# A change to a kernel

A Trainium2 kernel in raw Bass. Each change is traced through the code before it is run; then its result is given, and at the end why.

## The inputs

From the reference program:

~~~python
kernel_name = 'mk_gnn_preln_d4_gnn_r8_60ff62'
~~~

The reference program's inputs, by name, type and shape:

~~~text
x: float32 [6250, 160]
src: int32 [100000]
dst: int32 [100000]
edge_attr_10: float32 [100000, 10]
edge_attr_16: float32 [100000, 16]
edge_attr_3: float32 [100000, 3]
edge_attr_4: float32 [100000, 4]
edge_attr_64: float32 [100000, 64]
edge_attr_8: float32 [100000, 8]
node_vec1: float32 [6250, 1]
node_vec1_n2: float32 [6250, 1]
node_vec1_n3: float32 [6250, 1]
L0_gnn_Wfc1: float32 [16, 64]
L0_gnn_Wfc2: float32 [64, 192]
L0_gnn_Wsc0: float32 [64, 64]
L0_gnn_Wsc1: float32 [32, 32]
L0_gnn_Wl1_0: float32 [64, 64]
L0_gnn_Wl1_1: float32 [32, 32]
L0_gnn_Wl2_s: float32 [96, 64]
L0_gnn_Wl2_v: float32 [96, 32]
L0_gnn_Wa: float32 [96, 1]
L1_gnn_Ws_sc_a: float32 [64, 64]
L1_gnn_Wv_sc_a: float32 [32, 32]
L1_gnn_Ws_sc_c: float32 [64, 64]
L1_gnn_Wv_sc_c: float32 [32, 32]
L1_gnn_Ws_l1_a: float32 [64, 64]
L1_gnn_Wv_l1_a: float32 [32, 32]
L1_gnn_Ws_l1_c: float32 [64, 64]
L1_gnn_Wv_l1_c: float32 [32, 32]
L1_gnn_W_fc1: float32 [10, 100]
L1_gnn_W_fc2: float32 [100, 192]
L1_gnn_Ws_l2_a: float32 [96, 96]
L1_gnn_Wv_l2_a: float32 [96, 96]
L1_gnn_Ws_l2_c: float32 [96, 96]
L1_gnn_Wv_l2_c: float32 [96, 96]
L1_gnn_Ws_l3: float32 [96, 64]
L1_gnn_Wv_l3: float32 [96, 32]
L2_gnn_W_skip0: float32 [64, 96]
L2_gnn_W_skip1: float32 [32, 32]
L2_gnn_W_nl0: float32 [64, 64]
L2_gnn_W_nl1: float32 [32, 32]
L2_gnn_W_fc1: float32 [64, 64]
L2_gnn_W_fc2: float32 [64, 224]
L2_gnn_W_out_s: float32 [96, 96]
L2_gnn_W_out_v: float32 [128, 32]
L3_gnn_Wsc0: float32 [64, 64]
L3_gnn_Wsc1: float32 [32, 32]
L3_gnn_Wl1_0: float32 [64, 64]
L3_gnn_Wl1_1: float32 [32, 32]
L3_gnn_Wfc1: float32 [8, 64]
L3_gnn_Wfc2: float32 [64, 64]
L3_gnn_Wfc3: float32 [64, 192]
L3_gnn_Wl2_s: float32 [96, 64]
L3_gnn_Wl2_v: float32 [96, 32]
L3_gnn_Wa: float32 [96, 1]
~~~

## The kernel

This version passes the check below. Parts that the changes do not touch are left out, as marked.

~~~python
from contextlib import ExitStack
import concourse.bass as bass
from concourse import mybir
ALU = mybir.AluOpType
ACT = mybir.ActivationFunctionType
F32 = mybir.dt.float32
I32 = mybir.dt.int32
I16 = mybir.dt.int16
AX_X = mybir.AxisListType.X
N, E, D = 6250, 100000, 160
S, V = 64, 32
P = 128
NT = -(-N // P)
# ... lines 14 to 16 left out
REST = P * EM
NLAST = E - REST - P
# ... lines 19 to 25 stand in the diff
OFF_BUCKET = 64 * P
HC = 4
RING = 4
ROUNDS = EC // (RING * HC)
# ... lines 30 to 33 left out
SLOT_OPS = 11
ROW_D = dict(w=40, a16=0, a10=16, a8=26, sh=34, dl=38, idx=39)
ROW_S = dict(w=71, a64=0, sh=64, dl=69, idx=70)
LAYERS = [
    dict(aw=385, xw=450, col=ROW_D["a16"], by_act=1, wn=192, rows=ROW_D, nout=161),
    dict(aw=384, xw=450, col=ROW_D["a10"], by_act=1, wn=192, rows=ROW_D, nout=320),
    dict(aw=480, xw=544, col=ROW_S["a64"], by_act=3, wn=224, rows=ROW_S, nout=192),
    dict(aw=384, xw=450, col=ROW_D["a8"], by_act=2, wn=192, rows=ROW_D, nout=161),
]
VM0, COUNT, CROSS = 96, 384, 384
PAIR_STEP = ROW_D["w"]
PAIR_ROWS = PAIR_STEP + ROW_D["sh"]
NC_IDENT, NC_TRI, NC_IOTA, NC_ONES, NC_BUCKET, NC_STEP = 0, 128, 256, 384, 512, 512 + NT
# ... lines 47 to 58 left out
def gnn_kernel(nc, A, out):
    with ExitStack() as ctx:
        sem = lambda name: ctx.enter_context(nc.semaphore(name))
        rows_d = nc.dram_tensor("rows_by_dst", (SLOTS, ROW_D["w"]), F32).ap()
        rows_s = nc.dram_tensor("rows_by_src", (SLOTS, ROW_S["w"]), F32).ap()
        table = nc.dram_tensor("node_table", (NT * P, D), F32).ap()
# ... lines 65 to 68 left out
        top = [0]
        def cut(*shape):
            n = 1
            for s in shape:
                n *= s
            off = top[0]
            top[0] += n
            assert top[0] <= TOTAL, (top[0], TOTAL)
            v = arena[:, off:off + n]
            if len(shape) == 2:
                v = v.rearrange("p (a b) -> p a b", b=shape[1])
            elif len(shape) == 3:
                v = v.rearrange("p (a b c) -> p a b c", b=shape[1], c=shape[2])
            elif len(shape) == 4:
                v = v.rearrange("p (a b c d) -> p a b c d", b=shape[1], c=shape[2], d=shape[3])
            return v
        const = cut(NCONST)
        ident = const[:, NC_IDENT:NC_IDENT + P]
        tri = const[:, NC_TRI:NC_TRI + P]
        iota = const[:, NC_IOTA:NC_IOTA + P]
# ... lines 89 to 117 left out
        top[0] = work_base
        vec_sq, vec_norm = cut(EC, 3), cut(3, EC)
        top[0] = work_base
# ... lines 121 to 124 left out
        top[0] = TOTAL - keep
# ... lines 126 to 129 left out
        for L, c in enumerate(LAYERS):
# ... lines 131 to 133 left out
            b["agg"] = cut(NT, c["aw"])
            b["w1"] = {0: lambda: cut(128), 1: lambda: cut(2, 100), 2: lambda: cut(64), 3: lambda: cut(128)}[L]()
            b["w2"] = cut(c["wn"] if L == 1 else 2 * c["wn"])
            if L == 3:
                b["wmid"] = cut(128)
# ... lines 139 to 141 left out
            b["om"] = cut(3, c["nout"])
            if L == 2:
# ... lines 144 to 163 stand in the diff
            b["hTv"] = [cut(P) for _ in range(2)]
            b["u"] = [cut(352) for _ in range(2)]
            b["utmp"] = [cut(320) for _ in range(2)]
            b["sk"] = [cut(192) for _ in range(2)]
            b["scal"] = [cut(8) for _ in range(2)]
            top[0] = rings
            b["_pad"] = cut(2 * D + 4 * P + 2 * 352 + 2 * 320 + 2 * 192 + 16)
            b["aggS"] = [cut(c["aw"]) for _ in range(2)]
            if L == 2:
                b["aTA"] = [cut(P) for _ in range(2)]
            b["aTB"] = [cut(4, P) for _ in range(2)]
# ... lines 175 to 180 stand in the diff
                assert top[0] <= KEPT
                top[0] = rings + 2 * D + 4 * P + 2 * 352 + 2 * 320 + 2 * 192 + 16
                st16, st10, st8, st4 = ([cut(CC, w) for _ in range(2)] for w in (16, 10, 8, 4))
                pay_d = [cut(CC, ROW_D["w"]) for _ in range(2)]
                adr = [cut(CC).bitcast(I32) for _ in range(2)]
                pay_rest = cut(2, ROW_D["w"])
                assert top[0] <= rings + 8000
            B.append(b)
        B[2]["ws"] = arena[:, B[2]["agg_off"] + 20000:B[2]["agg_off"] + 21280].rearrange("p (a b) -> p a b", b=640)
        bank = ctx.enter_context(nc.psum_tensor("bank", [P, 8, 512], F32))
# ... lines 191 to 196 stand in the diff
        x_in = sem("x_in")
        weights_in = sem("weights_in")
# ... lines 199 to 216 left out
        rows_in = [sem(f"rows_in{i}") for i in range(4)]
        gath_in = [sem(f"gath_in{i}") for i in range(4)]
        prod_free = sem("prod_free")
        turned, turned_sb, hidden1, hidden1_sb, hidden2, hidden_sb = (
            sem(n) for n in ("turned", "turned_sb", "hidden1", "hidden1_sb", "hidden2", "hidden_sb"))
        e_scaled, dot_step = sem("e_scaled"), sem("dot_step")
        w_ready, first_products, copies_done, x_ready = sem("w_ready"), sem("first_products"), sem("copies_done"), sem("x_ready")
# ... lines 224 to 247 left out
        def weight_loads(L):
# ... lines 249 to 287 left out
            if L == 0:
                for g in range(2):
                    at = PAIR_STEP * g + c["col"]
                    r.append((b["w1"][at:at + 16, 64 * g:64 * g + 64], A["L0_gnn_Wfc1"]))
                    r.append((hi[64 * g:64 * g + 64, 192:384], A["L0_gnn_Wfc2"]))
            if L == 1:
                for g in range(2):
                    at = PAIR_STEP * g + c["col"]
# ... lines 296 to 301 left out
            if L == 3:
                for g in range(2):
                    at = PAIR_STEP * g + c["col"]
# ... lines 305 to 310 left out
        def first_round(L, part):
            at = 0
            for l in range(L + 1):
                for name, n in (("pre", IN_PRE[l - 1] if l else 0), ("edges", IN_EDGES[l] if l < 2 else 0),
# ... lines 315 to 317 left out
                    at += n
        def stage_of(L, k):
            return 4 * L + k - 1
        tile_at = lambda t: bass.ds(X0 + t * D, D)
        x_tile = lambda t: arena[:, tile_at(t)]
        def agg_tile(L, t):
            return arena[:, bass.ds(B[L]["agg_off"] + t * LAYERS[L]["aw"], LAYERS[L]["aw"])]
        def out_count(upto, s):
            tiles = NT - NT // 2 if s == 0 else NT // 2
            return sum(16 * tiles * (2 if L == 2 else 1) for L in range(upto))
# ... lines 328 to 334 stand in the diff
        mask_off = sq_off + NT
        ln_rstd_off = mask_off + 2 * NT + 3 * NT
        ln_bias_off = ln_rstd_off + NT
        def arena_col(off, t):
            return arena[:, off + t:off + t + 1] if isinstance(t, int) else arena[:, bass.ds(t + off, 1)]
        @block.sync
        def _(sp):
# ... lines 342 to 352 left out
            for name, at, w in (("edge_attr_16", ROW_D["a16"], 16), ("edge_attr_10", ROW_D["a10"], 10),
                                ("edge_attr_8", ROW_D["a8"], 8), ("edge_attr_4", ROW_D["sh"], 4)):
                sp.dma_start(pay_rest[:, 0, at:at + w], A[name][REST:REST + P, :]).then_inc(rest_in, 16)
                sp.dma_start(pay_rest[0:NLAST, 1, at:at + w], A[name][REST + P:E, :]).then_inc(rest_in, 16)
# ... lines 357 to 386 left out
            def load_payload(r, s):
# ... lines 388 to 390 left out
                col = r * (RING * HC) + HC * s
# ... lines 392 to 402 left out
            for L, c in enumerate(LAYERS):
# ... lines 404 to 415 left out
                def store(t, s, k):
                    sp.wait_ge(u_ready, k + 2)
                    sp.dma_start(table[bass.ds(t * P, P), :], b["u"][s][:, 0:D]).then_inc(table_out[s], 16)
                    if L == 2:
                        sp.dma_start(skip_dram[bass.ds(t * P, P), :], b["u"][s][:, 160:352]).then_inc(table_out[s], 16)
# ... lines 421 to 443 left out
                if L == 0:
                    sp.wait_ge(prefilled_s, 16 * -(-(SLOTS * ROW_S["w"] // P) // 2048))
                stage(sp, stage_of(L, 2))
                R = rows_s if L == 2 else rows_d
                w = c["rows"]["w"]
                per_quad = R.rearrange("(q p u) w -> p q (u w)", p=P, u=4)
                def load(q, s, k):
                    sp.wait_ge(x_ready, k)
                    sp.wait_ge(copies_done, k)
                    sp.dma_start(b["rows"][s].rearrange("p a b -> p (a b)"), per_quad[:, q, :] if isinstance(q, int) else
# ... lines 454 to 460 stand in the diff
                if moving:
                    load_iteration(0, first_round(L, "edges"))
                    with sp.Fori(1, moving) as i:
# ... lines 464 to 471 stand in the diff
                if L == 2:
                    def fetch(t, s, k):
                        if k is not None:
                            sp.wait_ge(o_y, k)
                        sp.dma_start(b["sk"][s], skip_dram[bass.ds(t * P, P), :]).then_inc(skip_in[s], 16)
# ... lines 477 to 488 left out
        def _(pool):
# ... lines 490 to 492 left out
            def scatter_rows(i, s):
                pool.wait_ge(payload_ready, i * 2 + (s + 1))
                pool.sem_inc(pool_steps, 1)
                for j in range(CC):
                    pool.indirect_dma_start(
                        out=rows_d, out_offset=bass.IndirectOffsetOnAxis(ap=adr[s][:, j:j + 1], axis=0),
                        in_=pay_d[s][:, j, :], in_offset=None).then_inc(scattered[s], 16)
            def scatter_rest():
                pool.wait_ge(rest_in, 16 * 8)
                pool.sem_inc(pool_steps, 1)
                pool.wait_ge(rest_ready, 1)
                pool.sem_inc(pool_steps, 1)
# ... lines 505 to 508 left out
            def send(s, j, r):
                last = isinstance(r, int) and r == ROUNDS - 1 and s == RING - 1
                if last and j > 1:
                    return
                n = (P, NLAST)[j] if last else P
                if j == 0:
                    pool.wait_ge(payload_in[s], r * 32 + (48 if last else 32))
                    pool.sem_inc(pool_steps, 1)
                w = ROW_S["w"]
                pool.indirect_dma_start(
                    out=rows_s, out_offset=bass.IndirectOffsetOnAxis(ap=pay_s[s].bitcast(I32)[0:n, j, w:w + 1], axis=0),
                    in_=pay_s[s][0:n, j, 0:w], in_offset=None).then_inc(sent[s], 16)
# ... lines 521 to 530 left out
            for L, c in enumerate(LAYERS):
                b = B[L]
                first = [b["w1"], b["w2"]] + ([b["wmid"]] if L == 3 else []) + [b["ws"], b["pv"], b["oa"], b["om"]] + ([b["oc"]] if L == 2 else [])
# ... lines 534 to 537 left out
                if L == 0:
                    pool.wait_ge(prefilled_d, 16 * -(-(SLOTS * ROW_D["w"] // P) // 2048))
                    pool.sem_inc(pool_steps, 1)
# ... lines 541 to 547 left out
                else:
# ... lines 549 to 553 left out
                        send_rounds(first_round(L, "pre"), IN_PRE[L - 1])
                    if L == 2:
# ... lines 556 to 586 stand in the diff
                if L == 2:
                    def take(t, s, k):
# ... lines 589 to 596 left out
        def _(act):
            act.wait_ge(const_in, 16)
            def load_chunk(k, s):
                for name, st in (("edge_attr_16", st16), ("edge_attr_10", st10), ("edge_attr_8", st8), ("edge_attr_4", st4)):
                    w = A[name].shape[1]
                    act.dma_start(st[s].rearrange("p c w -> p (c w)"),
                                  A[name][0:REST, :].rearrange("(p c) w -> p (c w)", c=EM)[:, bass.ds(k * (CC * w), CC * w)]).then_inc(stage_in[s], 16)
            def fill(i, s, more=True):
                k = i * 2 + s
                cols = bass.ds(k * CC, CC)
# ... lines 607 to 618 left out
                act.activation(pay_[:, :, r["sh"]:r["sh"] + 4], st4[s], ACT.Copy).then_inc(payload_ready, 1)
# ... lines 620 to 631 left out
            for L, c in enumerate(LAYERS):
# ... lines 633 to 650 left out
                def normed(t, s, k):
                    act.wait_ge(hT_ready, k)
                    act.activation(b["h"][s], x_tile(t), ACT.Relu, bias=arena_col(ln_bias_off, t),
                                   scale=arena_col(ln_rstd_off, t)).then_inc(h_ready, 1)
                def second(t, s, k):
                    act.wait_ge(f_ready, k)
                    act.activation(b["utmp"][s], bank[:, f_bank(L, s) + 1, 0:320], ACT.Copy, scale=arena_col(nv_off + NT, t)).then_inc(f_tmp, 1)
                NB = NT * L
                if L == 0:
# ... lines 660 to 662 left out
                    act.activation(pay_rest[:, :, r["dl"]:r["dl"] + 1], low_d[:, EM:EM + 2].rearrange("p (c o) -> p c o", o=1), ACT.Copy).then_inc(rest_ready, 1)
# ... lines 664 to 683 left out
                    for t in range(NT - 3, NT):
                        second(t, t % 2, NB + t + 1)
# ... lines 686 to 752 stand in the diff
                    act.activation(b["aggS"][s], agg_tile(L, t), ACT.Copy, scale=arena_col(recip_off, t) if L == 0 else 1.0).then_inc(agg_st, 1)
                def after(t, s, k):
                    if L == 1:
                        act.wait_ge(o_ready, k)
                        act.activation(b["utmp"][s][:, 0:160], bank[:, 4 + s, 160:320], ACT.Copy, scale=arena_col(mask_off + NT, t)).then_inc(o_tmp, 1)
# ... lines 758 to 780 left out
        def _(pe):
            pe.sem_inc(hT_ready, 2)
            pe.sem_inc(agg_T, 2)
# ... lines 784 to 789 left out
            for L, c in enumerate(LAYERS):
# ... lines 791 to 803 left out
                def turn_h(s, k):
                    pe.wait_ge(h_ready, k)
                    pe.transpose(bank[0:96, s, P:2 * P], b["h"][s][:, 64:160], ident)
                    pe.transpose(bank[0:64, s, 0:P], b["h"][s][:, 0:64], ident).then_inc(hT_ready, 1)
# ... lines 808 to 828 left out
                        turn_h(1 - s, i * 2 + (NB + s + 2))
                        mix(s, i * 2 + (NB + s + 1), i * 2 + (NB + s + 1))
# ... lines 831 to 908 stand in the diff
                    a = b["aggS"][s]
                    if L == 2:
                        pe.transpose(bank[0:96, 2 * s, 0:P], a[:, CROSS:CROSS + 96], ident)
                    for v in range(4):
                        ins = pe.transpose(bank[0:96, 2 * s + 1, P * v:P * (v + 1)], a[:, 96 * v:96 * v + 96], ident)
# ... lines 914 to 941 left out
        def _(dve):
            step = Count(dve_step)
# ... lines 944 to 951 stand in the diff
            dve.sem_inc(node_x, 2)
            dve.memset(idx_d[:, EM:ES], OFF_BUCKET).then_inc(off_set, 1)
# ... lines 954 to 962 left out
            for o, (idx, addr, low, landed) in enumerate(((idx_d, addr_d, low_d, idx_in), (idx_s, addr_s, low_s, idx_s_in))):
# ... lines 964 to 971 left out
                def count(k, buf):
                    dve.tensor_scalar(buf[:, 0:EC], bucket[:, 0:EC], bval(k), 0.0, ALU.is_equal, ALU.add,
                                      accum_out=totals[:, bass.ds(k, 1)]).then_inc(dve_step, 1)
# ... lines 975 to 1000 left out
                def chunk_slots(k, s):
                    cols, at = bass.ds(k * CC, CC), lambda n: k * SLOT_OPS + n + 1
# ... lines 1003 to 1051 left out
            half = (NT + 1) // 2
# ... lines 1053 to 1060 left out
            for L, c in enumerate(LAYERS):
                b = B[L]
                xw, wn = c["xw"], c["wn"]
# ... lines 1064 to 1139 left out
                def finish(t, s, k, kout, ks):
# ... lines 1141 to 1144 left out
                    if L == 1:
                        dve.wait_ge(f_tmp, ks)
                        dve.scalar_tensor_tensor(out=u[:, 0:320], in0=f[:, 0:320], scalar=arena_col(nv_off, t), in1=b["utmp"][s],
                                                 op0=ALU.mult, op1=ALU.add).then_inc(u_ready, 1)
                    elif L == 2:
                        dve.tensor_copy(u[:, 0:352], f[:, 0:352]).then_inc(u_ready, 1)
                    else:
                        dve.tensor_scalar(u[:, 0:320], f[:, 0:320], arena_col(nv_off, t), None, ALU.mult).then_inc(u_ready, 1)
                    if L != 2:
                        dve.wait_ge(u_ready, k + 2)
                        dve.tensor_tensor(x_tile(t), x_tile(t), u[:, 160:320], ALU.add)
# ... lines 1156 to 1160 left out
                with dve.Fori(0, NT // 2 - 1) as i:
                    for s in range(2):
                        evacuate(1 - s, i * 2 + (NB + s + 4))
# ... lines 1164 to 1185 stand in the diff
                    dve.wait_ge(w_ready, k)
                    w1e0 = X[:, :, xw - 64:xw]
                    dve.tensor_tensor(w1e0, W[:, :, 64:128], G[:, :, 0:64], ALU.mult).then_inc(first_products, 1)
                    dve.wait_ge(dot_step, k * 2 - 1)
                    ins = dve.tensor_reduce(dot, esh.rearrange("p g m v -> p g v m"), AX_X, ALU.add)
                    dve.wait_ge(e_scaled, k)
                    if L == 2:
                        ins = dve.tensor_tensor(b["cC"][s], cA, cB, ALU.subtract)
                    ins.then_inc(dot_step, 1)
                    Xv = by_m(X[:, :, VM0:VM0 + 288])
                    dve.tensor_tensor(X[:, :, 0:64], W[:, :, 0:64], E0[:, :, 0:64], ALU.mult)
                    dve.tensor_tensor(Xv[:, :, :, 64:96], w_m(128), by_m(E0[:, :, 64:160]), ALU.mult)
                    dve.wait_ge(dot_step, k * 2)
                    ins = dve.tensor_tensor(X[:, :, 64:96], W[:, :, 160:192], dot, ALU.mult)
# ... lines 1200 to 1230 stand in the diff
                if L == 0:
                    counts = b["agg"][:, :, COUNT]
# ... lines 1233 to 1240 left out
                def result(t, s, k, ks, kk, k_skip):
# ... lines 1242 to 1244 left out
                    if L in (0, 3):
                        sc = b["scal"][s][:, 0:1]
                        dve.tensor_scalar(sc, o[:, 0:1], arena_col(sq_off, t), None, ALU.mult).then_inc(dve_step, 1)
                        dve.wait_ge(dve_step, ks)
                        dve.scalar_tensor_tensor(out=xt, in0=o[:, 1:161], scalar=sc, in1=xt, op0=ALU.mult, op1=ALU.add).then_inc(node_x, 1)
                    if L == 1:
                        dve.wait_ge(o_tmp, kk)
                        dve.scalar_tensor_tensor(out=u[:, 0:160], in0=o[:, 0:160], scalar=arena_col(mask_off, t), in1=b["utmp"][s][:, 0:160],
                                                 op0=ALU.mult, op1=ALU.add).then_inc(dve_step, 1)
                        dve.wait_ge(dve_step, ks)
                        dve.tensor_tensor(xt, xt, u[:, 0:160], ALU.add).then_inc(node_x, 1)
                    if L == 2:
                        dve.wait_ge(skip_in[s], k_skip)
                        dve.tensor_tensor(u[:, 0:192], o[:, 0:192], b["sk"][s], ALU.add).then_inc(o_y, 1)
# ... lines 1259 to 1261 left out
                        dve.tensor_tensor(u[:, 256:352].rearrange("p (v m) -> p v m", m=3), u[:, 96:192].rearrange("p (v m) -> p v m", m=3),
                                          gt[:, 64:96].unsqueeze(2).to_broadcast([P, 32, 3]), ALU.mult).then_inc(dve_step, 1)
                        dve.wait_ge(dve_step, ks)
                        dve.tensor_tensor(xt, xt, u[:, 192:352], ALU.add).then_inc(node_x, 1)
# ... lines 1266 to 1290 left out
~~~

## The check

Each version is built for the chip and then run in the instruction-level simulator with its race detector on. The run must end, and the outputs must be finite and agree with the reference within bounds. A version can fail by a data race, a semaphore race, a deadlock, NaN or inf, wrong values, a read of memory that it has not written, or a refusal by the build. The simulator fills memory that was never written with NaN and refuses most reads of bytes that still belong to an earlier tile.

## Change 1, to the kernel above

~~~diff
--- before.py
+++ after.py
@@ -19,7 +19,7 @@
 PAIRS = -(-((E + NT * 255) // 256) // 8) * 8
 QUADS = PAIRS // 2
 ITERS = PAIRS // 8
-SLOTS = (QUADS + 2) * 512
+SLOTS = (QUADS + 3) * 512
 CC = 30
 CHUNKS = EM // CC
 ES = (CHUNKS + 1) * CC
@@ -144,20 +144,21 @@
                 b["oc"] = cut(c["nout"])
             rings = top[0]
             b["rows"] = [cut(4, c["rows"]["w"]) for _ in range(4)]
-            b["gath"] = [cut(2, D) for _ in range(4)]
-            b["X"] = [cut(2, c["xw"]) for _ in range(2)]
-            b["S"] = [cut(2, P) for _ in range(2)]
-            b["esh"] = [cut(2, 3, V) for _ in range(2)]
-            b["dot"] = [cut(2, V) for _ in range(2)]
+            b["gath"] = [cut(4, D) for _ in range(4)]
+            b["X"] = [cut(4, c["xw"]) for _ in range(2)]
+            b["S"] = [cut(4, P) for _ in range(2)]
+            b["esh"] = [cut(4, 3, V) for _ in range(2)]
+            b["dot"] = [cut(4, V) for _ in range(2)]
             if L == 2:
-                b["cA"], b["cB"] = ([cut(2, 3, V) for _ in range(4)] for _ in range(2))
-                b["cC"] = [cut(2, 3, V) for _ in range(2)]
+                b["cA"], b["cB"] = ([cut(4, 3, V) for _ in range(2)] for _ in range(2))
+                b["cC"] = [cut(4, 3, V) for _ in range(2)]
             else:
-                b["E0"] = [cut(2, D) for _ in range(4)]
+                b["E0"] = [cut(4, D) for _ in range(2)]
             b["tT"] = [cut(4 if L == 2 else 2, P) for _ in range(2)]
             b["hT"] = [cut(4 if L == 1 else 2, P) for _ in range(2)]
             if L == 3:
                 b["h1T"] = [cut(2, P) for _ in range(2)]
+            rings_end = top[0]
             top[0] = rings
             b["h"] = [cut(D) for _ in range(2)]
             b["hTs"] = [cut(P) for _ in range(2)]
@@ -175,6 +176,7 @@
             if L in (0, 1, 3):
                 top[0] = max(top[0], rings + 8000)
             b["ws"] = cut(2, 640) if L != 2 else None
+            top[0] = max(top[0], rings_end)
             assert L > 1 or top[0] <= KEPT
             if L == 0:
                 addr_d, low_d, idx_s = cut(ES).bitcast(I32), cut(ES), cut(ES).bitcast(I32)
@@ -191,6 +193,18 @@
         onehot_p = bank[:, 2:5, :].rearrange("p a b -> p (a b)")[:, 0:NT * (CC + 1)].rearrange("p (k c) -> p k c", c=CC + 1)
         bucket_p = bank[:, 5, 0:NT]
         f_bank = lambda L, s: 6 + s if L == 0 else 4 + 2 * s
+        flat_bank = bank.rearrange("p a b -> p (a b)")
+        HALVES = 768
+        def halves(at):
+            return flat_bank[:, at:at + 2 * HALVES].rearrange("p (a w) -> p a w", w=HALVES)[:, :, 0:256]
+        def w_bank(s):
+            return flat_bank[:, 256 * s:256 * s + 4 * HALVES].rearrange("p (u w) -> p u w", w=HALVES)
+        def turn_bank(u, n=1):
+            at = 512 + HALVES * (u // 2) + P * (u % 2)
+            return flat_bank[:, at:at + P * n]
+        def hidden_bank(u, n=1):
+            at = 2048 + HALVES * (u // 2) + P * (u % 2)
+            return flat_bank[:, at:at + P * n]
         stage_end, front_end = sem("stage_end"), sem("front_end")
         const_in = sem("const_in")
         idx_in, idx_s_in, off_set, zero_set = sem("idx_in"), sem("idx_s_in"), sem("off_set"), sem("zero_set")
@@ -328,7 +342,7 @@
         def rows_base(L, q):
             return L * (ITERS + (1 if q < 2 else 0))
         def gath_base(L, s):
-            return L * (2 * ITERS + (1 if s == 0 else 0))
+            return L * (ITERS + (1 if s == 0 else 0))
         nv_off = X0 + NT * D
         recip_off = nv_off + 3 * NT
         sq_off = recip_off + NT
@@ -454,7 +468,7 @@
                                  per_quad[:, bass.ds(q, 1), :].rearrange("p a b -> p (a b)")).then_inc(rows_in[s], 16)
                 def load_iteration(i, r):
                     for s in range(4):
-                        load(i * 4 + s, s, i * 8 + ((PAIRS + 1) * L + 2 * s + 2))
+                        load(i * 4 + s, s, i * 4 + ((QUADS + 1) * L + s + 1))
                         if r is not None:
                             load_payload(r, s)
                 moving = IN_EDGES[L] if L < 2 else 0
@@ -464,8 +478,8 @@
                         load_iteration(i, i + first_round(L, "edges"))
                 with sp.Fori(moving, ITERS) as i:
                     load_iteration(i, None)
-                for s in range(2):
-                    load(QUADS + s, s, (PAIRS + 1) * L + 2 * (QUADS + s) + 2)
+                for s in range(3 if L == 3 else 2):
+                    load(QUADS + s, s, (QUADS + 1) * L + QUADS + s + 1)
                 stage(sp, stage_of(L, 3))
                 if L < 2:
                     load_rounds(first_round(L, "post"), IN_POST[L])
@@ -556,31 +570,29 @@
                         for s in range(RING):
                             pool.wait_ge(sent[s], 16 * HC * ROUNDS - (16 * (HC - 2) if s == RING - 1 else 0))
                 stage(pool, stage_of(L, 2))
-                def gather(rs, q, s, k_rows, k_free):
-                    pool.wait_ge(rows_in[q], k_rows)
+                def gather(s, k_rows, k_free, r):
+                    pool.wait_ge(rows_in[s], k_rows)
                     pool.sem_inc(pool_steps, 1)
                     pool.wait_ge(prod_free, k_free)
                     pool.sem_inc(pool_steps, 1)
-                    for g in range(2):
-                        u = 2 * (rs % 2) + g
+                    for u in range(4):
                         col = c["rows"]["idx"]
                         pool.indirect_dma_start(
-                            out=b["gath"][s][:, g, :], out_offset=None, in_=table,
-                            in_offset=bass.IndirectOffsetOnAxis(ap=b["rows"][q].bitcast(I32)[:, u, col:col + 1], axis=0),
+                            out=b["gath"][s][:, u, :], out_offset=None, in_=table,
+                            in_offset=bass.IndirectOffsetOnAxis(ap=b["rows"][s].bitcast(I32)[:, u, col:col + 1], axis=0),
                         ).then_inc(gath_in[s], 16)
+                        if r is not None:
+                            send(s, u, r)
                 def gather_iteration(i, r):
-                    for k in range(8):
-                        gather(k, k // 2, k % 4, i * 16 + 16 * (rows_base(L, k // 2) + 1), i * 8 + ((PAIRS + 1) * L + k + 1))
-                        if r is not None:
-                            for j in range(HC // 2):
-                                send(k // 2, HC // 2 * (k % 2) + j, r)
+                    for s in range(4):
+                        gather(s, i * 16 + 16 * (rows_base(L, s) + 1), i * 4 + ((QUADS + 1) * L + s + 1), r)
                 moving = IN_EDGES[L] if L < 2 else 0
                 if moving:
                     with pool.Fori(0, moving) as i:
                         gather_iteration(i, i + first_round(L, "edges"))
                 with pool.Fori(moving, ITERS) as i:
                     gather_iteration(i, None)
-                gather(0, 0, 0, 16 * (rows_base(L, 0) + ITERS + 1), (PAIRS + 1) * L + PAIRS + 1)
+                gather(0, 16 * (rows_base(L, 0) + ITERS + 1), (QUADS + 1) * L + QUADS + 1, None)
                 stage(pool, stage_of(L, 3))
                 if L < 2:
                     send_rounds(first_round(L, "post"), IN_POST[L])
@@ -686,67 +698,73 @@
                 stage(act, stage_of(L, 2))
                 def act_turn(par, kt):
                     act.wait_ge(turned, kt)
-                    rowsn, cols = (ROW_S["w"], 512) if L == 2 else (PAIR_ROWS, 256)
-                    act.activation(b["tT"][par][0:rowsn, :, :], bank[0:rowsn, 0, 0:cols].rearrange("p (a b) -> p a b", b=P),
-                                   ACT.Copy).then_inc(turned_sb, 1)
+                    tT = b["tT"][par]
+                    if L == 2:
+                        act.activation(tT[0:ROW_S["w"], :, :].rearrange("p (a v) b -> p a (v b)", v=2), halves(512)[0:ROW_S["w"], :, :], ACT.Copy).then_inc(turned_sb, 1)
+                    else:
+                        act.activation(tT[0:PAIR_ROWS, :, :], turn_bank(0, 2)[0:PAIR_ROWS, :].rearrange("p (a b) -> p a b", b=P),
+                                       ACT.Copy).then_inc(turned_sb, 1)
                 def act_hidden(par, kh):
                     act.wait_ge(hidden1, kh)
+                    first = hidden_bank(0, 2).rearrange("p (a b) -> p a b", b=P)
                     if L == 0:
-                        act.activation(b["hT"][par], bank[:, 1, 0:256].rearrange("p (a b) -> p a b", b=P), ACT.Silu, scale=0.25).then_inc(hidden_sb, 1)
+                        act.activation(b["hT"][par], first, ACT.Silu, scale=0.25).then_inc(hidden_sb, 1)
                     elif L == 1:
-                        act.activation(b["hT"][par][0:100, :, :], bank[0:100, 1, :].rearrange("p (a b) -> p a b", b=P), ACT.Silu).then_inc(hidden_sb, 1)
+                        act.activation(b["hT"][par][0:100, :, :].rearrange("p (a v) b -> p a (v b)", v=2), halves(2048)[0:100, :, :], ACT.Silu).then_inc(hidden_sb, 1)
                     elif L == 2:
-                        act.activation(b["hT"][par], bank[:, 1, 0:256].rearrange("p (a b) -> p a b", b=P), ACT.Relu).then_inc(hidden_sb, 1)
+                        act.activation(b["hT"][par], first, ACT.Relu).then_inc(hidden_sb, 1)
                     else:
-                        act.activation(b["h1T"][par], bank[:, 1, 0:256].rearrange("p (a b) -> p a b", b=P), ACT.Gelu_apprx_tanh,
-                                       scale=8.0 ** -0.5).then_inc(hidden1_sb, 1)
+                        act.activation(b["h1T"][par], first, ACT.Gelu_apprx_tanh, scale=8.0 ** -0.5).then_inc(hidden1_sb, 1)
                 def act_hidden2(par, kh):
                     act.wait_ge(hidden2, kh)
-                    act.activation(b["hT"][par], bank[:, 1, 256:512].rearrange("p (a b) -> p a b", b=P), ACT.Gelu_apprx_tanh,
+                    act.activation(b["hT"][par], hidden_bank(2, 2).rearrange("p (a b) -> p a b", b=P), ACT.Gelu_apprx_tanh,
                                    scale=0.125).then_inc(hidden_sb, 1)
-                def act_scale(n, i):
-                    gs, q = n % 4, (n // 2) % 4
-                    act.wait_ge(gath_in[gs], i * 64 + 32 * (gath_base(L, gs) + 1 + n // 4))
+                def act_scale(q, i, k_free):
+                    s, gs = q % 2, q % 4
+                    act.wait_ge(gath_in[gs], i * 64 + 64 * (gath_base(L, gs) + 1 + q // 4))
+                    act.wait_ge(prod_free, k_free)
                     sh = c["rows"]["sh"]
-                    for g in range(2):
-                        G = b["gath"][gs][:, g, :]
-                        col = lambda m: b["rows"][q][:, 2 * (n % 2) + g, sh + m:sh + m + 1]
+                    for u in range(4):
+                        G = b["gath"][gs][:, u, :]
+                        col = lambda m: b["rows"][gs][:, u, sh + m:sh + m + 1]
                         if L == 2:
-                            act.activation(b["cA"][gs][:, g, 2, :], G[:, 64:96], ACT.Copy, scale=col(1))
-                            ins = act.activation(b["cB"][gs][:, g, 0, :], G[:, 128:160], ACT.Copy, scale=col(1))
+                            act.activation(b["cA"][s][:, u, 2, :], G[:, 64:96], ACT.Copy, scale=col(1))
+                            ins = act.activation(b["cB"][s][:, u, 0, :], G[:, 128:160], ACT.Copy, scale=col(1))
                         else:
-                            ins = act.activation(b["E0"][gs][:, g, :], G, ACT.Copy, scale=col(0))
+                            ins = act.activation(b["E0"][s][:, u, :], G, ACT.Copy, scale=col(0))
                     ins.then_inc(e_scaled, 1)
                 by_act = c["by_act"]
-                def act_last(n, kp):
-                    act.wait_ge(first_products, kp)
-                    s, q = n % 2, (n // 2) % 4
-                    for g in range(2):
+                def act_last(q, k):
+                    act.wait_ge(first_products, k)
+                    for u in range(4):
                         for m in range(3 - by_act, 3):
                             sh = c["rows"]["sh"] + m + (0 if L == 2 else 1)
                             v = VM0 + 96 * m
-                            ins = act.activation(b["X"][s][:, g, v:v + 64], b["X"][s][:, g, c["xw"] - 64:c["xw"]], ACT.Copy,
-                                                 scale=b["rows"][q][:, 2 * (n % 2) + g, sh:sh + 1])
+                            ins = act.activation(b["X"][q % 2][:, u, v:v + 64], b["X"][q % 2][:, u, c["xw"] - 64:c["xw"]], ACT.Copy,
+                                                 scale=b["rows"][q][:, u, sh:sh + 1])
                     ins.then_inc(copies_done, 1)
-                QB, PB = (QUADS + 2) * L, (PAIRS + 1) * L
+                QB, PB = (QUADS + 2) * L, (QUADS + 1) * L
                 act_turn(0, QB + 1)
                 act_turn(1, QB + 2)
                 act_hidden(0, QB + 1)
                 if L == 3:
                     act_hidden2(0, 1)
                 act_hidden(1, QB + 2)
-                act_scale(0, 0)
+                if L == 3:
+                    act_turn(0, QB + 3)
+                    act_hidden2(1, 2)
+                    act_hidden(0, QB + 3)
+                act_scale(0, 0, PB + 3)
+                ahead = 3 if L == 3 else 2
                 with act.Fori(0, ITERS) as i:
                     for q in range(4):
-                        act_last(2 * q, i * 8 + (PB + 2 * q + 1))
-                        act_scale(2 * q + 1, i)
-                        act_turn(q % 2, i * 4 + (QB + q + 3))
+                        act_last(q, i * 4 + (PB + q + 1))
+                        act_turn((q + ahead) % 2, i * 4 + (QB + q + ahead + 1))
+                        act_scale(q + 1, i, i * 4 + (PB + q + 4))
                         if L == 3:
-                            act_hidden2((q + 1) % 2, i * 4 + (q + 2))
-                        act_last(2 * q + 1, i * 8 + (PB + 2 * q + 2))
-                        act_scale(2 * q + 2, i)
-                        act_hidden(q % 2, i * 4 + (QB + q + 3))
-                act_last(0, PB + PAIRS + 1)
+                            act_hidden2(q % 2, i * 4 + (q + 3))
+                        act_hidden((q + ahead) % 2, i * 4 + (QB + q + ahead + 1))
+                act_last(0, PB + QUADS + 1)
                 stage(act, stage_of(L, 3))
                 def take(t, s, k):
                     act.wait_ge(agg_T, k)
@@ -831,78 +849,90 @@
                 mix(0, NB + NT, NB + NT)
                 stage(pe, stage_of(L, 2))
                 wn = c["wn"]
-                QB, PB = (QUADS + 2) * L, (PAIRS + 1) * L
-                def turn(q, par, k_rows, k_bank):
+                QB, PB = (QUADS + 2) * L, (QUADS + 1) * L
+                def turn(q, k_rows, k_bank):
                     pe.wait_ge(rows_in[q], k_rows)
                     if k_bank is not None:
                         pe.wait_ge(turned_sb, k_bank)
                     rows = b["rows"][q]
                     if L == 2:
                         for u in range(4):
-                            ins = pe.transpose(bank[0:ROW_S["w"], 0, P * u:P * u + P], rows[:, u, :], ident)
+                            ins = pe.transpose(turn_bank(u)[0:ROW_S["w"], :], rows[:, u, :], ident)
                     else:
                         flat = rows.rearrange("p a b -> p (a b)")
                         for v in range(2):
-                            ins = pe.transpose(bank[0:PAIR_ROWS, 0, P * v:P * v + P],
+                            ins = pe.transpose(turn_bank(v)[0:PAIR_ROWS, :],
                                                flat[:, 2 * PAIR_STEP * v:2 * PAIR_STEP * v + PAIR_ROWS], ident)
                     ins.then_inc(turned, 1)
                 def first_layer(par, k_turned, k_bank):
                     pe.wait_ge(turned_sb, k_turned)
                     if k_bank is not None:
-                        pe.wait_ge(hidden_sb, k_bank)
+                        pe.wait_ge(hidden1_sb if L == 3 else hidden_sb, k_bank)
                     tT = b["tT"][par]
                     if L == 2:
                         for g in range(2):
-                            ins = pe.matmul(bank[64 * g:64 * g + 64, 1, 0:256], b["w1"][0:ROW_S["w"], :],
+                            ins = pe.matmul(hidden_bank(0, 2)[64 * g:64 * g + 64, :], b["w1"][0:ROW_S["w"], :],
                                             tT[0:ROW_S["w"], g:4:2, :], start=True, stop=True, tile_position=(0, 64 * g))
                     elif L == 1:
                         for u in range(4):
-                            ins = pe.matmul(bank[0:100, 1, P * u:P * u + P], b["w1"][0:PAIR_ROWS, u % 2, :],
+                            ins = pe.matmul(hidden_bank(u)[0:100, :], b["w1"][0:PAIR_ROWS, u % 2, :],
                                             tT[0:PAIR_ROWS, u // 2, :], start=True, stop=True)
                     else:
-                        ins = pe.matmul(bank[:, 1, 0:256], b["w1"][0:PAIR_ROWS, :], tT[0:PAIR_ROWS, :, :], start=True, stop=True)
+                        ins = pe.matmul(hidden_bank(0, 2), b["w1"][0:PAIR_ROWS, :], tT[0:PAIR_ROWS, :, :], start=True, stop=True)
                     ins.then_inc(hidden1, 1)
-                def second_layer(par, k):
+                def second_layer(par, k, k_bank):
                     pe.wait_ge(hidden1_sb, k)
+                    if k_bank is not None:
+                        pe.wait_ge(hidden_sb, k_bank)
                     for v in range(2):
-                        ins = pe.matmul(bank[:, 1, 256 + P * v:256 + P * v + P], b["wmid"], b["h1T"][par][:, v, :], start=True, stop=True)
+                        ins = pe.matmul(hidden_bank(2 + v), b["wmid"], b["h1T"][par][:, v, :], start=True, stop=True)
                     ins.then_inc(hidden2, 1)
-                def edge_weights(rp, par, s, k_hidden, k_free):
+                def edge_weights(par, k_hidden, k_free):
                     pe.wait_ge(hidden_sb, k_hidden)
                     pe.wait_ge(prod_free, k_free)
-                    if L == 1:
+                    for v in range(2):
                         for g in range(2):
-                            ins = pe.matmul(bank[:, 2 + s, wn * g:wn * g + wn], b["hT"][par][0:100, 2 * rp + g, :], b["w2"][0:100, :],
-                                            start=True, stop=True)
-                    else:
-                        ins = pe.matmul(bank[:, 2 + s, 0:2 * wn], b["hT"][par][:, rp, :], b["w2"], start=True, stop=True)
+                            W = w_bank(par)[:, 2 * v + g, 0:wn]
+                            if L == 1:
+                                ins = pe.matmul(W, b["hT"][par][0:100, 2 * v + g, :], b["w2"][0:100, :], start=True, stop=True)
+                            else:
+                                half = slice(64 * g, 64 * g + 64)
+                                ins = pe.matmul(W, b["hT"][par][half, v, :], b["w2"][half, wn * g:wn * g + wn],
+                                                start=True, stop=True, tile_position=(64 * g, 0))
                     ins.then_inc(w_ready, 1)
-                def sums(s, k_x, k_free):
-                    pe.wait_ge(x_ready, k_x + 8)
-                    pe.wait_ge(copies_done, k_x + 8)
+                def sums(s, j, k_x, k_free):
+                    pe.wait_ge(x_ready, k_x)
+                    pe.wait_ge(copies_done, k_x)
                     pe.wait_ge(summed, k_free)
                     X, Sx = b["X"][s], b["S"][s]
                     for g in range(2):
-                        ins = pe.matmul(bank[:, 4 + 2 * s, 0:c["aw"]], Sx[:, g, :], X[:, g, 0:c["aw"]], start=g == 0, stop=g == 1)
+                        ins = pe.matmul(bank[:, 6 + j, 0:c["aw"]], Sx[:, 2 * j + g, :], X[:, 2 * j + g, 0:c["aw"]], start=g == 0, stop=g == 1)
                     ins.then_inc(sums_ready, 1)
-                turn(0, 0, 16 * (rows_base(L, 0) + 1), QB if L else None)
-                turn(1, 1, 16 * (rows_base(L, 1) + 1), QB + 1)
-                first_layer(0, QB + 1, QB if L else None)
+                def rows_count(q):
+                    return 16 * (rows_base(L, q % 4) + 1 + q // 4)
+                turn(0, rows_count(0), QB if L else None)
+                turn(1, rows_count(1), QB + 1)
+                first_layer(0, QB + 1, (QB if 0 < L < 3 else None))
                 if L == 3:
-                    second_layer(0, 1)
-                first_layer(1, QB + 2, QB + 1)
-                edge_weights(0, 0, 0, QB + 1, PB + 3)
+                    second_layer(0, 1, None)
+                    first_layer(1, QB + 2, 1)
+                    turn(2, rows_count(2), QB + 2)
+                    edge_weights(0, QB + 1, PB + 3)
+                    second_layer(1, 2, QB + 1)
+                    first_layer(0, QB + 3, 2)
+                else:
+                    first_layer(1, QB + 2, QB + 1)
+                    edge_weights(0, QB + 1, PB + 3)
+                ahead = 3 if L == 3 else 2
                 with pe.Fori(0, ITERS) as i:
                     for q in range(4):
-                        nq = (q + 2) % 4
-                        turn(nq, q % 2, i * 16 + 16 * (rows_base(L, nq) + (1 if q < 2 else 2)), i * 4 + (QB + q + 2))
+                        edge_weights((q + 1) % 2, i * 4 + (QB + q + 2), i * 4 + (PB + q + 4))
+                        turn((q + ahead) % 4, i * 16 + rows_count(q + ahead), i * 4 + (QB + q + ahead))
+                        sums(q % 2, 0, i * 4 + (PB + q + 5), i * 8 + (PAIRS * L + 2 * q + 1))
                         if L == 3:
-                            second_layer((q + 1) % 2, i * 4 + (q + 2))
-                        edge_weights(1, q % 2, 1, i * 4 + (QB + q + 1), i * 8 + (PB + 2 * q + 4))
-                        sums(0, i * 8 + (PB + 2 * q + 1), i * 8 + (PAIRS * L + 2 * q + 1))
-                        first_layer(q % 2, i * 4 + (QB + q + 3), i * 4 + (QB + q + 2))
-                        edge_weights(0, (q + 1) % 2, 0, i * 4 + (QB + q + 2), i * 8 + (PB + 2 * q + 5))
-                        sums(1, i * 8 + (PB + 2 * q + 2), i * 8 + (PAIRS * L + 2 * q + 2))
+                            second_layer(q % 2, i * 4 + (q + 3), i * 4 + (QB + q + 2))
+                        first_layer((q + ahead) % 2, i * 4 + (QB + q + ahead + 1), i * 4 + ((0 if L == 3 else QB) + q + ahead))
+                        sums(q % 2, 1, i * 4 + (PB + q + 5), i * 8 + (PAIRS * L + 2 * q + 2))
                 stage(pe, stage_of(L, 3))
                 def turn_sums(s, k):
                     pe.wait_ge(agg_st, k)
@@ -944,8 +974,8 @@
             def then(ins):
                 step.up(ins)
                 dve.wait_ge(dve_step, step.n)
-            dve.sem_inc(x_ready, 8)
-            dve.sem_inc(copies_done, 8)
+            dve.sem_inc(x_ready, 4)
+            dve.sem_inc(copies_done, 4)
             dve.sem_inc(prod_free, 4)
             dve.sem_inc(summed, 2)
             dve.sem_inc(u_ready, 2)
@@ -1164,22 +1194,23 @@
                         finish(i * 2 + (s + 2), s, i * 2 + (NB + s + 3), i * per + (out_count(L, s) + per), i * 2 + (s + 3))
                 finish(NT - 1, 0, NB + NT, out_count(L, 0) + per * (NT // 2), NT)
                 stage(dve, stage_of(L, 2))
-                QB, PB = (QUADS + 2) * L, (PAIRS + 1) * L
+                PB = (QUADS + 1) * L
                 rw = c["rows"]
-                def products(rp, q, gs, s, k_gath, k):
+                def products(gs, k_gath, k):
                     dve.wait_ge(gath_in[gs], k_gath)
+                    s = gs % 2
                     X, G, esh, dot = b["X"][s], b["gath"][gs], b["esh"][s], b["dot"][s]
-                    E0 = G if L == 2 else b["E0"][gs]
-                    W = bank[:, 2 + s, 0:2 * wn].rearrange("p (g w) -> p g w", w=wn)
-                    rows, onehot = b["rows"][q][:, 2 * rp:2 * rp + 2, :], b["S"][s]
+                    E0 = G if L == 2 else b["E0"][s]
+                    W = w_bank(s)
+                    rows, onehot = b["rows"][gs], b["S"][s]
                     sh1 = rw["sh"] + (0 if L == 2 else 1)
-                    sh = lambda m, n, w: rows[:, :, sh1 + m:sh1 + m + n].unsqueeze(3).to_broadcast([P, 2, n, w])
+                    sh = lambda m, n, w: rows[:, :, sh1 + m:sh1 + m + n].unsqueeze(3).to_broadcast([P, 4, n, w])
                     by_m = lambda a: a.rearrange("p g (m v) -> p g m v", m=3)
-                    w_m = lambda o: W[:, :, o:o + V].unsqueeze(2).to_broadcast([P, 2, 3, V])
+                    w_m = lambda o: W[:, :, o:o + V].unsqueeze(2).to_broadcast([P, 4, 3, V])
                     e1 = by_m(G[:, :, 64:160])
                     ins = dve.tensor_tensor(esh, e1, sh(0, 3, V), ALU.mult)
                     if L == 2:
-                        cA, cB = b["cA"][gs], b["cB"][gs]
+                        cA, cB = b["cA"][s], b["cB"][s]
                         dve.tensor_tensor(cA[:, :, 0:2, :], e1[:, :, 1:3, :], sh(2, 2, V), ALU.mult)
                         ins = dve.tensor_tensor(cB[:, :, 1:3, :], e1[:, :, 0:2, :], sh(2, 2, V), ALU.mult)
                     ins.then_inc(dot_step, 1)
@@ -1200,31 +1231,32 @@
                     if L == 2:
                         ins = dve.tensor_tensor(by_m(X[:, :, CROSS:CROSS + 96]), w_m(192), b["cC"][s], ALU.mult)
                     ins.then_inc(prod_free, 1)
-                    ins = dve.tensor_tensor(onehot, iota.unsqueeze(1).to_broadcast([P, 2, P]),
-                                            rows[:, :, rw["dl"]:rw["dl"] + 1].to_broadcast([P, 2, P]), ALU.is_equal)
+                    ins = dve.tensor_tensor(onehot, iota.unsqueeze(1).to_broadcast([P, 4, P]),
+                                            rows[:, :, rw["dl"]:rw["dl"] + 1].to_broadcast([P, 4, P]), ALU.is_equal)
                     if c["by_act"] < 3:
                         n = 3 - c["by_act"]
                         dve.wait_ge(first_products, k)
-                        ins = dve.tensor_tensor(Xv[:, :, 0:n, 0:64], w1e0.unsqueeze(2).to_broadcast([P, 2, n, 64]), sh(0, n, 64), ALU.mult)
+                        ins = dve.tensor_tensor(Xv[:, :, 0:n, 0:64], w1e0.unsqueeze(2).to_broadcast([P, 4, n, 64]), sh(0, n, 64), ALU.mult)
                     ins.then_inc(x_ready, 1)
                 def add(s, tile, k_sums, k_prev):
                     dve.wait_ge(sums_ready, k_sums)
                     dve.wait_ge(summed, k_prev)
                     a = agg_tile(L, tile)
-                    sm = bank[:, 4 + 2 * s, 0:c["aw"]]
+                    sm = bank[:, 6 + s, 0:c["aw"]]
                     dve.tensor_tensor(a, a, sm, ALU.add).then_inc(summed, 1)
                 brow = bucket_rows[1 if L == 2 else 0]
                 def iteration(i):
-                    for r in range(8):
-                        n = r + 1
-                        products(n % 2, (n // 2) % 4, n % 4, n % 2,
-                                 i * 64 + 32 * (gath_base(L, n % 4) + 1 + n // 4), i * 8 + (PB + n + 1))
-                        tile = dve.value_load(brow[0:1, bass.ds(i * 8 + r, 1)], min_val=0, max_val=NT - 1)
-                        add(r % 2, tile, i * 8 + (PAIRS * L + r + 1), i * 8 + (PAIRS * L + r + 2))
+                    for q in range(4):
+                        n = q + 1
+                        products(n % 4, i * 64 + 64 * (gath_base(L, n % 4) + 1 + n // 4), i * 4 + (PB + n + 1))
+                        for j in range(2):
+                            r = 2 * q + j
+                            tile = dve.value_load(brow[0:1, bass.ds(i * 8 + r, 1)], min_val=0, max_val=NT - 1)
+                            add(j, tile, i * 8 + (PAIRS * L + r + 1), i * 8 + (PAIRS * L + r + 2))
                 if L == 0:
                     for s in range(2):
                         dve.memset(b["X"][s][:, :, COUNT:COUNT + 1], 1.0)
-                products(0, 0, 0, 0, 32 * (gath_base(L, 0) + 1), PB + 1)
+                products(0, 64 * (gath_base(L, 0) + 1), PB + 1)
                 with dve.Fori(0, ITERS) as i:
                     iteration(i)
                 stage(dve, stage_of(L, 3))
~~~

### Trace

1. The diff, in order.
 - `SLOTS` grows from `(QUADS + 2) * 512` to `(QUADS + 3) * 512`, which lengthens `rows_d` and `rows_s`.
 - The rings go from 2 to 4 units per trip: `gath`, `X`, `S`, `esh`, `dot`, `cA`, `cB`, `cC`, `E0`. `cA`, `cB` and `E0` drop from four buffers to two. `top` is raised to `rings_end`.
 - PSUM is cut anew through `halves`, `w_bank`, `turn_bank` and `hidden_bank`.
 - The counts of `gath_base`; SP: the counts of `load`, plus a third tail load in L 3.
 - Pool: `gather` handles four units, with `send` inside its loop.
 - ACT and PE: counts per quad, L 3 running three quads ahead, row-tiled `edge_weights`, sums in banks 6 and 7.
 - DVE: initial increments 8 become 4, and `products` covers a quad.

2. Rows: does the L 3 tail stay in bounds and counted? Quad `QUADS+2` ends at row `(QUADS+3)*512`, the new size. `rows_count(6)` is `16*(rows_base(L,2)+2)`. At the last trip, q = 3, PE turns quad `QUADS+2` and waits for `ITERS+1` loads of `rows[2]`, which the third tail load supplies. Reuse: load of quad n waits for `x_ready` and `copies_done` at n+1. With 4 added at the start, that means quad n-4 is finished. For n = 0 it is already met, and for n = 4 it needs quad 0. The counts agree.

3. Gather: four indirect DMAs add 64, and `gath_base` has one extra trip for s = 0. `products(1)` waits for 64 and quad 4 for 128 on `gath_in[0]`. Gather n waits for `prod_free` n+1, so products of n-4 are done. ACT's reading of the buffer precedes `e_scaled`, which DVE waits for before its `prod_free` increment. No later gather can fill an earlier wait. `send(s, u, r)` still runs j = 0..3, and HC is 4.

4. Does the two-deep `E0` get overwritten early? `act_scale(q + 1, i, i * 4 + (PB + q + 4))` writes quad n+1 once products of n-1 have incremented `prod_free`. The last reads of `E0`, and of `cA`/`cB` through `cC`, come before that increment in the DVE queue. L 2 uses the same wait. Closed.

5. Per-layer totals: `e_scaled`, `w_ready`, `first_products`, `copies_done`, `prod_free` and `x_ready` each gain 1 + 4*ITERS = QUADS+1, which is PB's step. `dot_step` gains twice that, as `k * 2` expects. `turned` and `hidden_sb` gain QUADS+2 in layers 0 to 2, which is QB's step. L 3 gains one more `turned`, but it is the last layer.

6. Could the queues block each other? PE at trip n issues `edge_weights` of n+1, turn, sums 0, first layer, sums 1. The first wait needs products of n-1, and ACT has already produced the hidden values for n+1. DVE does products n+1 and then adds n, so it needs exactly the PE command already issued. ACT does `act_last(n)` first, so `copies_done` for sums n arrives before ACT waits on the new first layer. In L 3, turn of n+3 needs rows free from n-1, which requires neither sums n nor a later PE command. Prologue of L 3: `hidden1_sb` 1, `hidden_sb` QB+1, `turned_sb` QB+3, `hidden1_sb` 2 are met in ACT's order. No cycle appears.

7. Buffer reuse in L 3: `act_hidden2` of n+2 rewrites `hT` of n after `act_last(n)` saw `first_products`, which follows `w_ready` of n. `h1T` is rewritten after the preceding `hidden2` wait. `X` and `S` are reused only after DVE has waited on both sums of the former quad. These close.

8. Operands: `tile_position=(64 * g, 0)` reads `hT` and `w2` from partitions 64g, so start and tile agree. Units are 2v+g, matching the `g:4:2` order of the first layer. The four outputs go to banks 0, 1, 3, 4 for par 0 and 0, 2, 3, 5 for par 1, so the two row tiles of a trip never share a bank. Sums widths up to 480 fit one bank, and each accumulation pair has its own bank.

9. SBUF: the L 0 ring is 640+2560+3600+1024+768+256+1280+512+512 = 11152 words and L 2 reaches 13936. `KEPT` and the arena's size are left out, so no total can be formed. `ws` at rings+8000 now lies under the ring. In L 2 it already sits inside `agg`, which fits a use in the node stage only; the lines that read it are left out.

10. Bank map in columns: W par 0 at 0, 768, 1536, 2304; par 1 at 256, 1024, 1792, 2560; turn at 512 and 1280; hidden at 2048 and 2816. The bytes are disjoint. Banks are 512 columns wide, so bank 0 holds W unit 0 of both parities and bank 3 holds unit 2 of both. Bank 4 holds hidden units 0 and 1 and W par 0 unit 3.

11. Are the two parities ordered by engine? Before the loop PE writes par 0 into columns 0:wn and raises `w_ready`. DVE then runs products 0, reading bank 0. At loop start PE issues `edge_weights(1, QB + 2, PB + 4)`. In L 0 that is `prod_free` 4, satisfied by `dve.sem_inc(prod_free, 4)`. Its other wait, `hidden_sb` 2, comes from ACT alone. So PE may write bank 0 columns 256:448, and bank 3, while DVE reads bank 0 columns 0:192 or bank 3, in the same quadrants. A middle trip is the same: writing n+1 waits only for products n-1, while products n reads. The old code had W in `bank[:, 2 + s, ...]`, one bank per parity.

12. The Trainium skill's PSUM page says a TensorE write and a VectorE read in one bank and quadrant collide even at disjoint columns. ACT reading hidden columns of bank 4 beside DVE reading W there is a second such pair. No printed semaphore separates either one.

13. Weighing: counts, buffers and queue order close. The unordered bank sharing of step 11 exists from the first trip and recurs on every quad, so a detector that works by bank meets it at once. A detector that compares bytes only would let the version through. The forecast is a PSUM bank conflict, with real doubt about that granularity.

Verdict before the run: it fails with a data race (chance of passing: 46 in 100).

### Result

The version failed with a data race.

~~~text
PsumBankConflict: PSUM bank conflict (core 0): Activation READ(bank) and the earlier PE WRITE(bank) both use PSUM bank 4, partitions 0-31, and nothing orders them: the earlier instruction is PE instruction #210 and engine Activation is only synchronized with PE instructions through #206.
Prior Instruction I-4867 :  PE Matmult out=[dt.float32@bank_set+2304:[[4096, 128], [1, 192]]] in=[dt.float32@arena_set+3350291:[[51900, 64], [1, 192]], dt.float32@arena_set+3362247:[[51900, 64], [1, 128]]] start_tensor_calc=True stop_tensor_calc=True tile_size=(64, 128) tile_position=(64, 0)  update:S[w_ready]++1
Current Instruction I-3810 : ACT Activation wait:S[hidden1]>=2 out=[dt.float32@arena_set+40775:[[51900, 128], [1, 256]]] in=[dt.float32@bank_set+2048:[[4096, 128], [1, 256]], 0, 0.25, 0] func=ActivationFunctionType.Silu  update:S[hidden_sb]++1
~~~

## Trying a fix

Steps 10 to 12 found the shared banks, but not this pair. PE's prior write at 2304, 192 columns, is `edge_weights(0, QB + 1, PB + 3)`, unit 3. ACT's current read at 2048, 256 columns, is `act_hidden(1, QB + 2)` in L 0. Both lie in bank 4. `hidden1` >= 2 comes from `first_layer(1, ...)`, issued before that write. The stride `HALVES = 768` caused this. A repair needs four W banks, two for sums, one for turning and one for hidden values. With nothing ordering their writes, the two row tiles of `edge_weights` cannot share a W bank, so full-height matmuls return, as in the old code. In L 3 one hidden bank also needs `first_layer` after ACT's `hidden2` read; only `hidden_sb` counts that. More waits alone would serialise PE against DVE.

~~~diff
--- before.py
+++ after.py
@@ -195,14 +195,14 @@
         f_bank = lambda L, s: 6 + s if L == 0 else 4 + 2 * s
         flat_bank = bank.rearrange("p a b -> p (a b)")
-        HALVES = 768
+        HALVES = 256
         def halves(at):
             return flat_bank[:, at:at + 2 * HALVES].rearrange("p (a w) -> p a w", w=HALVES)[:, :, 0:256]
         def w_bank(s):
-            return flat_bank[:, 256 * s:256 * s + 4 * HALVES].rearrange("p (u w) -> p u w", w=HALVES)
+            return flat_bank[:, 1024 + 1024 * s:1024 + 1024 * s + 4 * HALVES].rearrange("p (u w) -> p u w", w=HALVES)
         def turn_bank(u, n=1):
             at = 512 + HALVES * (u // 2) + P * (u % 2)
             return flat_bank[:, at:at + P * n]
         def hidden_bank(u, n=1):
-            at = 2048 + HALVES * (u // 2) + P * (u % 2)
+            at = HALVES * (u // 2) + P * (u % 2)
             return flat_bank[:, at:at + P * n]
         stage_end, front_end = sem("stage_end"), sem("front_end")
@@ -711,5 +711,5 @@
                         act.activation(b["hT"][par], first, ACT.Silu, scale=0.25).then_inc(hidden_sb, 1)
                     elif L == 1:
-                        act.activation(b["hT"][par][0:100, :, :].rearrange("p (a v) b -> p a (v b)", v=2), halves(2048)[0:100, :, :], ACT.Silu).then_inc(hidden_sb, 1)
+                        act.activation(b["hT"][par][0:100, :, :].rearrange("p (a v) b -> p a (v b)", v=2), halves(0)[0:100, :, :], ACT.Silu).then_inc(hidden_sb, 1)
                     elif L == 2:
                         act.activation(b["hT"][par], first, ACT.Relu).then_inc(hidden_sb, 1)
@@ -868,5 +868,5 @@
                     pe.wait_ge(turned_sb, k_turned)
                     if k_bank is not None:
-                        pe.wait_ge(hidden1_sb if L == 3 else hidden_sb, k_bank)
+                        pe.wait_ge(hidden_sb, k_bank)
                     tT = b["tT"][par]
                     if L == 2:
@@ -897,7 +897,5 @@
                                 ins = pe.matmul(W, b["hT"][par][0:100, 2 * v + g, :], b["w2"][0:100, :], start=True, stop=True)
                             else:
-                                half = slice(64 * g, 64 * g + 64)
-                                ins = pe.matmul(W, b["hT"][par][half, v, :], b["w2"][half, wn * g:wn * g + wn],
-                                                start=True, stop=True, tile_position=(64 * g, 0))
+                                ins = pe.matmul(W, b["hT"][par][:, v, :], b["w2"][:, wn * g:wn * g + wn], start=True, stop=True)
                     ins.then_inc(w_ready, 1)
                 def sums(s, j, k_x, k_free):
@@ -913,12 +911,12 @@
                 turn(0, rows_count(0), QB if L else None)
                 turn(1, rows_count(1), QB + 1)
-                first_layer(0, QB + 1, (QB if 0 < L < 3 else None))
+                first_layer(0, QB + 1, QB if L else None)
                 if L == 3:
                     second_layer(0, 1, None)
-                    first_layer(1, QB + 2, 1)
+                    first_layer(1, QB + 2, QB + 1)
                     turn(2, rows_count(2), QB + 2)
                     edge_weights(0, QB + 1, PB + 3)
                     second_layer(1, 2, QB + 1)
-                    first_layer(0, QB + 3, 2)
+                    first_layer(0, QB + 3, QB + 2)
                 else:
                     first_layer(1, QB + 2, QB + 1)
@@ -932,5 +930,5 @@
                         if L == 3:
                             second_layer(q % 2, i * 4 + (q + 3), i * 4 + (QB + q + 2))
-                        first_layer((q + ahead) % 2, i * 4 + (QB + q + ahead + 1), i * 4 + ((0 if L == 3 else QB) + q + ahead))
+                        first_layer((q + ahead) % 2, i * 4 + (QB + q + ahead + 1), i * 4 + (QB + q + ahead))
                         sums(q % 2, 1, i * 4 + (PB + q + 5), i * 8 + (PAIRS * L + 2 * q + 2))
                 stage(pe, stage_of(L, 3))
~~~

Hidden values take bank 0, turning bank 1, W banks 2 and 3 or 4 and 5, sums 6 and 7. The waits on `turned_sb`, `hidden_sb`, `prod_free` and `summed` then order every reuse. In L 3 the new wait is met in ACT's order, because `act_hidden2` of n+2 precedes `act_hidden` of n+3. Full-height products rely on zeros off the diagonal of `w2`, as the old code did. The main remaining risk is `ws` under the ring, whose users are left out. Chance of passing: 77 in 100.

The patched version passed the check.

The run confirms the cause and that the patch passes; the patched version was not run on a chip. The patch cures the fault: four units per trip stay. It gives up the row tiles of `edge_weights` and, in L 3, the freedom of `first_layer` from `act_hidden2`. The row tiles were given up because `w_bank`, with a step of 256 columns, puts units 0 and 1, which belong to different row tiles, in one bank. A layout with one W bank for each `g` would keep row tiles out of each other's banks, so full-height matmuls are a choice, not a necessity. The try's list of waits leaves out `hidden1_sb`: in L 3 it orders `second_layer`'s write to bank 0 after ACT's read of the first hidden layer. Another place to mend is bank 1's columns 256:512, unused in the edge stage of L 3. They could hold the second hidden layer, given a `turned_sb` wait in `second_layer` and a `hidden_sb` wait before `turn(2, ...)` in the prologue. No hunk was tested alone.

## Why change 1 failed

The deciding rule comes from the message and from the Trainium skill's PSUM page: two engines need an order when they use one bank and quadrant, whatever the columns. Before change 1, `bank[:, 1, ...]` for hidden values and `bank[:, 2 + s, ...]` for weights kept them in separate banks.

The fault would be real on trn2 where the accesses overlap in time: the page reports `PSUM_COLLISION` and wrong reads. Not run there.

The trace in hindsight. The forecast was right. Steps 10 to 12 decided it: step 10's map already put "hidden units 0 and 1 and W par 0 unit 3" in bank 4. The trace named other pairs of the same layout fault: PE with DVE in banks 0 and 3, and ACT with DVE in bank 4. It did not name all the shared banks: turning shares bank 1 with W par 0 unit 1 and, in L 2, bank 2 with W par 1 unit 1, and in L 1 and L 3 hidden values share bank 5 with W par 1 unit 3. The reported pair arises in the prologue, before the loop start of step 11. Step 9 rested on left-out lines. The failing version reached the simulator, so the asserts on `TOTAL` and `KEPT` held. The patched version leaves the place of `ws` as it was and passes, so its overlap with the ring did no harm in that run. The message settles the doubt in step 13 about bank granularity. The patched version has none of these pairs: the parities of W no longer share a bank, and neither hidden values nor turning share one with W.

To carry over. When a change repacks PSUM columns, list for each 512-column bank every engine that touches it, and require a semaphore chain between accesses of two different engines to the same bank and 32-partition quadrant even where the columns are disjoint, starting with the prologue.
